# A change to a kernel

A Trainium2 kernel in raw Bass. Each change is traced through the code before it is run; then its result is given, and at the end why.

## The inputs

From the reference program:

~~~python
kernel_name = 'mk_xattn_ffn_d1_seqx_r8_32c9e2'
~~~

The reference program's inputs, by name, type and shape:

~~~text
x: float32 [8, 256, 128]
ctx_1024: float32 [8, 64, 128]
L0_xattn_Wq: float32 [128, 128]
L0_xattn_bq: float32 [128]
L0_xattn_Wk: float32 [128, 128]
L0_xattn_bk: float32 [128]
L0_xattn_Wv: float32 [128, 128]
L0_xattn_bv: float32 [128]
L0_xattn_Wo: float32 [128, 128]
L0_xattn_bo: float32 [128]
L0_ffn_norm1_w: float32 [128]
L0_ffn_norm2_w: float32 [128]
L0_ffn_Wq: float32 [128, 128]
L0_ffn_Wdkv: float32 [64, 128]
L0_ffn_Wuk: float32 [128, 64]
L0_ffn_Wuv: float32 [128, 64]
L0_ffn_Wo: float32 [128, 128]
L0_ffn_ln_g: float32 [64]
L0_ffn_ln_b: float32 [64]
L0_ffn_gate_w: float32 [4, 128]
L0_ffn_gate_b: float32 [4]
L0_ffn_W1: float32 [4, 512, 128]
L0_ffn_b1: float32 [4, 512]
L0_ffn_W2: float32 [4, 128, 512]
L0_ffn_b2: float32 [4, 128]
~~~

## The kernel

This version passes the check below. Parts that the changes do not touch are left out, as marked.

~~~python
from contextlib import ExitStack
import concourse.bass as bass
import numpy as np
from concourse import mybir
F32 = mybir.dt.float32
F16 = mybir.dt.float16
BF16 = mybir.dt.bfloat16
I32 = mybir.dt.int32
ALU = mybir.AluOpType
ACT = mybir.ActivationFunctionType
AX_X = mybir.AxisListType.X
P = 128
B, T, D = 8, 256, 128
S = 64
TT = T // P
NT = B * TT
PAIRS = B // 2
LN_EPS, RMS_EPS = 1e-5, 1e-6
TOPK = 11
WARM = 8
GAIN = 64.0
LOWEST = -3.0e38
WKT, WVT, WQB, WO, BKV, CTX, BO = 0, 128, 256, 385, 513, 515, 1027
PACK1 = BO + D
H, DH, L = 16, 8, 64
SCALE = float(DH) ** -0.5
SROWS = 4 * DH + 1
RING = 4
CHUNK = 2 * (T + P)
UNITS = H // 2
MAXU = 3 * H // 4
WQ, WQR, WDKV, WOF, N1, N2, ROPE = 0, 128, 256, 320, 448, 449, 450
WUK, WUKR, WUV, LNG, LNB = 962, 1090, 1218, 1346, 1347
PACK2 = 1348
E, HID = 4, 512
HK = HID // P
REGION = TT * B + 1
SLOTS = NT + E - 1
RING3 = 4
ROW = 2 * D + 1
NOWHERE = 2 * NT * P
# ... lines 42 to 45 left out
def build(nc, x, pack1, dft_x, dft_k, inv, pack2, pack3, pack4, sorted_rows, out):
    with ExitStack() as ctx:
        def sb(name, shape, dt=F32):
            return ctx.enter_context(nc.sbuf_tensor(name, shape, dt))
        def sem(name):
            return ctx.enter_context(nc.semaphore(name))
        PS = ctx.enter_context(nc.psum_tensor("PS", [P, 8, 512], F32))
        X = sb("X", [P, NT, D])
        XB = sb("XB", [P, NT, D])
        XN = sb("XN", [P, NT, D])
# ... lines 56 to 78 left out
        def tiles(a, par, g):
            return a[:].rearrange("p (g a c h) d -> p g c a (h d)", a=2, c=2, h=TT)[:, g, par]
# ... lines 81 to 111 left out
        EX = [PS[:, 2 * n:2 * n + 2, :].rearrange("p a b -> p (a b)") for n in range(2)]
        AV = PS[:, 6, :]
        def blocks(a, first):
            return bass.AP(a.tensor, a.offset + first, [list(a.ap[0]), [P * H // 2, 2 * TT], [P + DH, H // 2], [1, DH]])
        MISC = PS[:, 7, :]
        def tile_of(a, b, t=0, n=1):
            return a[:].rearrange("p n d -> p (n d)")[:, bass.ds(b * T + t * P, n * P)]
        ones_ok, ones_in = sem("ones_ok"), sem("ones_in")
# ... lines 120 to 124 left out
        blank = sb("blank", [P, ROW])
        rows = sb("rows", [P, 2, TT, ROW])
        sq = sb("sq", [P, TT, P], BF16)
        ssq = sb("ssq", [P, TT])
        sqe = sb("sqe", [P, TT])
        rr = sb("rr", [P, TT])
        dot = sb("dot", [P, TT, E, D], BF16)
        logit = sb("logit", [P, TT, E])
        lead = sb("lead", [P, TT, 1])
        tied = sb("tied", [P, TT, E])
# ... lines 135 to 137 left out
        pos = sb("pos", [P, 2, TT], I32)
# ... lines 139 to 156 left out
        def view(*shape):
            nonlocal used
            n = int(np.prod(shape))
            used += n
            names = "abc"[:len(shape)]
            dims = {c: m for c, m in zip(names, shape)}
            return late[:, used - n:used].rearrange(f"p ({' '.join(names)}) -> p {' '.join(names)}", **dims)
# ... lines 164 to 166 left out
        w3_in, w3_ok, w4_in, w4_ok, blank_ok = (sem(n) for n in ("w3_in", "w3_ok", "w4_in", "w4_ok", "blank_ok"))
        ssq_ok, sqe_ok, rr_ok, xs_ok, rows_ok, logit_ok, choice, hit_ok, place_pe, place_ok, pos_ok, cum_ok = (
            sem(n) for n in ("ssq_ok", "sqe_ok", "rr_ok", "xs_ok", "rows_ok", "logit_ok", "choice", "hit_ok",
                             "place_pe", "place_ok", "pos_ok", "cum_ok"))
        sent, pad_in = [sem("sent0"), sem("sent1")], sem("pad_in")
        total_pe, table, slots_ok = sem("total_pe"), sem("table"), sem("slots_ok")
        srt_in = [sem(f"srt_in{k}") for k in range(RING3)]
# ... lines 174 to 188 left out
        sc_pe, exp_ok, mask_ok, av_pe = sem("sc_pe"), sem("exp_ok"), sem("mask_ok"), sem("av_pe")
        rec_ok, attn_ok, fin_pe, x2_ok, vst_ok = (sem(n) for n in (
            "rec_ok", "attn_ok", "fin_pe", "x2_ok", "vst_ok"))
        av_sb, nbias_ok = sem("av_sb"), sem("nbias_ok")
        x_in = [sem(f"x_in{c}") for c in range(4)]
# ... lines 194 to 204 left out
        def table_of(eng, table, first, n, most):
            return nc.values_load_multi_w_load_instructions(
                table[0:1, bass.ds(first, n)], engines=[eng.engine], min_val=0, max_val=most,
                skip_runtime_bounds_check_because="the table's entries are made from counts of tokens")[1]
        def hidden_tile(c):
            return w3[:, W1:W1 + E * HID].rearrange("p (e c k) -> p e c k", e=E, c=HK)[:, :, c]
        def by_expert(a):
            return a[:].rearrange("p (e k) -> p e k", e=E)
        def group(q, ahead):
            return RING3 + ahead if not isinstance(q, int) or q == 0 else SLOTS % RING3
        def later(s, n):
            return not isinstance(s, int) or s + n < SLOTS
        def has(b):
            return not isinstance(b, int) or 0 <= b < B
        def steps(eng, first, last):
            for i in range(first, 2):
                yield i, i % 2
            with eng.Fori(1, 3) as pair:
                yield 2 * pair, 0
                yield 2 * pair + 1, 1
            for i in range(6, last + 1):
                yield i, i % 2
        def slots(eng):
            for k in range(RING3):
                yield 0, k
            with eng.Fori(1, SLOTS // RING3) as q:
                for k in range(RING3):
                    yield q, k
            for k in range(SLOTS % RING3):
                yield SLOTS // RING3, k
        def early(i):
            return isinstance(i, int) and i < 0
        def wait(eng, s, value):
            if not isinstance(value, int) or value > 0:
                eng.wait_ge(s, value)
        def settle(eng, b):
            if not isinstance(b, int):
                eng.sem_inc(settled, 1)
        def stack(sp, b, par):
            wait(sp, sc_pe, UNITS * (b - 1))
            settle(sp, b)
            for n, done, dst in ((0, q_ok, qs), (1, k_ok, ks)):
                sp.wait_ge(done, b + 1)
                settle(sp, b)
                for c in range(4):
                    part = c // 2 if n == 0 else c % 2
                    sp.dma_start(dst[DH * c:DH * c + DH, par, :, :], parts[:, n, part, :]).then_inc(stack_in, 16)
        def m_row(sp, b, par, half):
            sp.wait_ge(m_neg, 2 * b + half + 1)
            settle(sp, b)
            wait(sp, sc_pe, UNITS * (b - 1))
            settle(sp, b)
            sp.dma_start(qs[4 * DH:SROWS, par, 8 * half:8 * half + 8, :], mneg[:, half, :]).then_inc(m_in[half], 16)
        def pad(eng, half):
            eng.wait_ge(slots_ok, 1)
            for at in table_of(eng, pad_at, half * E // 2, E // 2, (REGION * E - 1) * P):
                eng.dma_start(sorted_rows[bass.ds(at, P)], blank[:]).then_inc(pad_in, 16)
        @block.sync
        def _(sp):
# ... lines 264 to 286 left out
            for n in range(2):
                sp.wait_ge(sent[n], 16 * NT // 2)
            sp.wait_ge(pad_in, 16 * (E + E - 1))
            sp.wait_ge(slots_ok, 4)
            for q, k in slots(sp):
                s = RING3 * q + k
                at = sp.value_load(slot_row[0:1, bass.ds(s, 1)], min_val=0, max_val=(REGION * E + E - 2) * P)
                if not isinstance(q, int) or q:
                    sp.wait_ge(yT_pe, s - RING3 + 1)
                    sp.wait_ge(res_ok, s - RING3 + 1)
# ... lines 297 to 300 left out
        def negate(act, b, half):
            act.wait_ge(m_pe, 2 * b + half + 1)
            wait(act, m_in[half], 16 * b)
            act.activation(mneg[:, half, :], MISC[0:H // 2, 0:T], ACT.Copy, scale=-1.0).then_inc(m_neg, 1)
        def high_half(act, b, n, total, high):
            act.wait_ge(total, b + 1)
            wait(act, stack_in, 128 * b)
            act.activation(parts[:, n, 0, :], qk[:], ACT.Copy).then_inc(high, 1)
        def scaled(act, b):
            act.wait_ge(nbias_ok, b + 1)
            wait(act, prep_pe, 6 * b - 5)
            settle(act, b)
            for t in range(TT):
                act.activation(hs[:, t, :], tile_of(X, b, t), ACT.Identity, bias=nbias[:, 1, t:t + 1],
                               scale=ars[:, 1, t:t + 1]).then_inc(hs_ok, 1)
        def prep_act(act, b, u):
            if u == 3:
                act.wait_ge(prep_pe, 6 * b + 1)
                act.activation(hT[:], MISC[:, 0:T], ACT.Copy).then_inc(hT_sb, 1)
                for t in range(TT):
                    act.activation(tile_of(XN, b, t), tile_of(X, b, t), ACT.Identity, bias=nbias[:, 0, t:t + 1],
                                   scale=ars[:, 0, t:t + 1]).then_inc(xn1_ok, 1)
            if u == 4:
# ... lines 324 to 335 left out
        def _(act):
# ... lines 337 to 359 left out
            for i, par in steps(act, -2, 9):
                for u in range(UNITS):
# ... lines 362 to 367 left out
                    if u == 0 and has(i - 2):
                        b = i - 2
                        act.wait_ge(rr_ok, b + 1)
                        wait(act, sent[par], 16 * (b - par))
                        settle(act, b)
                        for t in range(TT):
                            act.activation(rows[:, par, t, 0:D], tile_of(XN, b, t), ACT.Copy,
                                           scale=rr[:, t:t + 1]).then_inc(rows_ok, 1)
                    if u == 1 and has(i):
                        negate(act, i, 1)
                    if u == 1 and has(i - 1):
# ... lines 379 to 381 left out
                        act.activation(avs[:], AV, ACT.Copy).then_inc(av_sb, 1)
                    if u == 7 and early(i) and not has(i + 1):
                        scaled(act, i + 3)
                    if u == 2 and has(i + 1):
# ... lines 386 to 388 left out
                        act.activation(blocks(vst[:, 1 - par], 0),
                                       MISC[:, 0:T].rearrange("p (n h d) -> p n h d", n=2 * TT, h=H // 2),
                                       ACT.Copy).then_inc(v_sb, 1)
                    if u == 2 and has(i + 2) and not (early(i) and has(i + 1)):
                        scaled(act, i + 2)
                    if has(i + 2):
                        prep_act(act, i + 2, u)
                    if u == 6 and has(i + 1):
                        negate(act, i + 1, 0)
                    if u == (6 if has(i) else 1) and has(i - 1):
                        b = i - 1
                        act.wait_ge(x2_ok, b + 1)
                        wait(act, sqe_ok, b)
                        settle(act, b)
                        for t in range(TT):
                            act.activation(sq[:, t, :], tile_of(XN, b, t), ACT.Square,
                                           accum_out=ssq[:, t:t + 1]).then_inc(ssq_ok, 1)
            pad(act, 1)
            def high_features(s, par):
                act.wait_ge(yT_pe, s + 1)
                wait(act, hid_pe, 2 * s - 2)
                act.activation(yh[:, par, :], PS[:, 0, 0:P], ACT.Copy).then_inc(yh_ok, 1)
            def relus(s, par, at):
                act.wait_ge(hid_pe, 2 * s + 1)
                wait(act, out_pe, s - 1)
                settle(act, s)
                for c in range(HK // 2):
                    act.activation(hT3[:, par, c], PS[:, 1 + 2 * par, P * c:P * c + P], ACT.Relu,
                                   bias=w3[:, B1:B1 + E * HK][:, bass.ds(at, HK)][:, c:c + 1]).then_inc(relu_ok[0], 1)
# ... lines 418 to 430 left out
        def mask(pool, n, u):
            p = probs[:, u % RING, :]
            pool.wait_ge(exp_ok, n + 1)
            settle(pool, n)
            for blocks in (p[:, 0:2 * T].rearrange("p (h q) -> p h q", h=2)[:, :, 0:P],
                           p[:, 2 * T:CHUNK].rearrange("p (h q) -> p h q", h=2)):
                pool.affine_select(out=blocks, in_=blocks, compare_op=ALU.is_ge, fill=0.0, base=0,
                                   pattern=[[0, 2], [1, P]], channel_multiplier=-1).then_inc(mask_ok, 1)
        @block.gpsimd
        def _(pool):
# ... lines 441 to 475 left out
            pool.memset(blank[:, 0:2 * D], 0.0).then_inc(blank_ok, 1)
            pool.wait_ge(w2_in, 16)
            pool.wait_ge(w3_in, 16)
            pool.tensor_copy(blank[:, 2 * D:ROW], w3[:, TOKEN + NT:TOKEN + NT + 1]).then_inc(blank_ok, 1)
            pool.tensor_scalar(w3[:, W1:W1 + E * HID], w3[:, W1:W1 + E * HID], w2[:, N2:N2 + 1], GAIN,
                               ALU.mult, ALU.mult).then_inc(w3_ok, 1)
            pool.tensor_scalar(w3[:, B1:B1 + E * HK], w3[:, B1:B1 + E * HK], GAIN, None, ALU.mult).then_inc(w3_ok, 1)
            pool.wait_ge(w4_in, 16)
            gate = w4[:, GATE:GATE + E * D].rearrange("p (e d) -> p e d", e=E)
            pool.tensor_tensor(gate, gate, w4[:, N2ROW:N2ROW + D].rearrange("p (e d) -> p e d", e=1).broadcast_to(
                [P, E, D]), ALU.mult).then_inc(w4_ok, 1)
            for c in range(HK):
                pool.wait_ge(w1_halves, HK + c)
                pool.tensor_tensor(by_expert(w1l[c]), hidden_tile(c), by_expert(w1h[c]), ALU.subtract).then_inc(
                    w1_halves, 1)
            for i, par in steps(pool, -2, 9):
                for u in range(UNITS):
                    if has(i):
                        mask(pool, UNITS * i + u, u)
                    if (u == 0 and has(i + 2) and not (early(i) and has(i + 1))) or (u == 3 and early(i) and not has(i + 1)):
                        b = i + 2 if u == 0 else i + 3
                        pool.wait_ge(a_aggr, TT * (b + 1))
                        wait(pool, hs_ok, TT * b)
                        wait(pool, xn1_ok, TT * b)
                        settle(pool, b)
                        pool.tensor_scalar(aeps[:, 0, :], amv[:, :, 1], LN_EPS, None, ALU.add).then_inc(a_eps, 1)
                        pool.tensor_scalar(aeps[:, 1, :], amv[:, :, 1], 1.0 + RMS_EPS, LN_EPS * RMS_EPS,
                                           ALU.mult, ALU.add).then_inc(a_eps, 1)
                        pool.wait_ge(a_eps, 2 * b + 2)
                        pool.tensor_tensor(ars[:], aeps[:], half[:, 0:2 * TT].rearrange("p (a b) -> p a b", b=TT),
                                           ALU.pow).then_inc(a_rstd, 1)
                    if u == 4 and has(i + 2):
                        b = i + 2
                        pool.wait_ge(l_aggr, TT * (b + 1))
                        wait(pool, latn_ok, TT * b)
                        settle(pool, b)
                        pool.tensor_scalar(leps[:], lmv[:, :, 1], LN_EPS, None, ALU.add).then_inc(l_eps, 1)
                        pool.wait_ge(l_eps, b + 1)
                        pool.tensor_tensor(lrs[:], leps[:], half[:, 0:TT], ALU.pow).then_inc(l_rstd, 1)
                    if u == (7 if has(i) else 0) and has(i - 1):
                        b = i - 1
                        pool.wait_ge(ssq_ok, TT * b + TT)
                        wait(pool, rr_ok, b)
                        settle(pool, b)
                        pool.tensor_scalar(sqe[:], ssq[:], 1.0 / D, RMS_EPS, ALU.mult, ALU.add).then_inc(sqe_ok, 1)
                        pool.wait_ge(sqe_ok, b + 1)
                        wait(pool, rows_ok, TT * b)
                        settle(pool, b)
                        pool.tensor_tensor(rr[:], sqe[:], half[:, 0:TT], ALU.pow).then_inc(rr_ok, 1)
                    if u == (7 if has(i) else 0) and has(i - 1):
                        b, n = i - 1, 1 - par
                        pool.wait_ge(x2_ok, b + 1)
                        wait(pool, sent[n], 16 * (b - n))
                        settle(pool, b)
                        for t in range(TT):
                            pool.tensor_tensor(rows[:, n, t, D:2 * D], tile_of(X, b, t), tile_of(XN, b, t),
                                               ALU.add).then_inc(xs_ok, 1)
                        pool.tensor_copy(rows[:, n, :, 2 * D], w3[:, bass.ds(TT * b + TOKEN, TT)]).then_inc(xs_ok, 1)
                    if u == (6 if has(i) else 4) and has(i - 2):
                        b = i - 2
                        pool.wait_ge(pos_ok, b + 1)
                        pool.wait_ge(xs_ok, (TT + 1) * (b + 1))
                        settle(pool, b)
                        for t in range(TT):
                            pool.indirect_dma_start(sorted_rows, bass.IndirectOffsetOnAxis(ap=pos[:, par, t:t + 1], axis=0),
                                                    rows[:, par, t, :], None).then_inc(sent[par], 16)
            pool.wait_ge(slots_ok, 4)
            def residual(q, k):
                s = RING3 * q + k
                at = pool.value_load(slot_b[0:1, bass.ds(s, 1)], min_val=0, max_val=D * (E - 1))
                pool.wait_ge(srt_in[k], 16 * (q + 1))
                wait(pool, fin_ok, s - RING3 + 1)
                settle(pool, s)
                pool.tensor_tensor(res[:, k, :], srt[:, k, D:2 * D], w4[:, B2:B2 + E * D][:, bass.ds(at, D)],
                                   ALU.add).then_inc(res_ok, 1)
            residual(0, 0)
            residual(0, 1)
            for q, k in slots(pool):
                s, par = RING3 * q + k, k % 2
                if later(s, 2):
                    residual(q + (k + 2) // RING3, (k + 2) % RING3)
                pool.wait_ge(fin_ok, s + 1)
                settle(pool, s)
                pool.indirect_dma_start(out.rearrange("b t d -> (b t) d"),
                                        bass.IndirectOffsetOnAxis(ap=where[:, k:k + 1], axis=0), fin[:, k, :],
                                        None, bounds_check=NT * P - 1, oob_is_err=False).then_inc(put[par], 16)
        def scores(pe, b, par, u):
            n = UNITS * b + u
            if u == 0:
                pe.wait_ge(m_in[0], 16 * (b + 1))
            if u == 4:
                pe.wait_ge(m_in[1], 16 * (b + 1))
            wait(pe, exp_ok, n - 1)
            for j in range(2):
                pe.matmul(EX[u % 2][:, T * j:T * j + T], ks[:, par, 2 * u + j, 0:P],
                          qs[:, par, 2 * u + j, :], start=True, stop=True)
            for j in range(2):
                ins = pe.matmul(EX[u % 2][:, 2 * T + P * j:2 * T + P * j + P], ks[:, par, 2 * u + j, P:T],
                                qs[:, par, 2 * u + j, P:T], start=True, stop=True)
            ins.then_inc(sc_pe, 1)
        def weigh(pe, b, par, u):
            n = UNITS * b + u
            pe.wait_ge(mask_ok, 2 * n + 2)
            if u == 0:
                wait(pe, av_sb, b)
                pe.wait_ge(v_sb, b + 1)
            for j in range(2):
                h = 2 * u + j
                out = AV[:, T * (h // 8):T * (h // 8) + T]
                pe.matmul(out, vst[:, par, 0, h, :], probs[:, u % RING, T * j:T * j + T], start=(h % 8 == 0),
# ... lines 586 to 589 left out
        def maxima(pe, b, par, v):
# ... lines 591 to 595 left out
            g, r = v // 3, v % 3
            rows = 4 * DH
            if r < 2:
                for j in range(2):
                    h = 4 * g + 2 * r + j
                    pe.matmul(bank[:, T * j:T * j + T], qs[0:rows, par, h, P:T], ks[0:rows, par, h, :],
                              start=(j == 0), stop=False, skip_group_check=True)
                ins = pe.matmul(bank.rearrange("p (h k) -> p h k", h=2)[:, :, P:T], identb[:], causal[:, 0:2, :],
                                start=False, stop=True, skip_group_check=True)
            else:
                for j in range(4):
                    h = 4 * g + j
                    pe.matmul(bank[:, P * j:P * j + P], qs[0:rows, par, h, 0:P], ks[0:rows, par, h, 0:P],
                              start=(j == 0), stop=False, skip_group_check=True)
                ins = pe.matmul(bank, identb[:], causal[:].rearrange("p a b -> p (a b)"),
                                start=False, stop=True, skip_group_check=True)
            ins.then_inc(max_pe, 1)
        def turn_maxima(pe, b, par, half):
# ... lines 614 to 618 left out
            elif has(b + 1):
                pe.wait_ge(k_tmp, b + 2)
            else:
                pe.wait_ge(m_neg, 2 * b + 1)
            for t in range(TT):
                ins = pe.transpose(MISC[0:H // 2, P * t:P * t + P], mx[:, par, t, 8 * half:8 * half + 8], ident[:])
            ins.then_inc(m_pe, 1)
        def finish(pe, b):
# ... lines 627 to 631 left out
            elif has(b + 1):
                pe.wait_ge(m_neg, 2 * b + 4)
            else:
                pe.wait_ge(place_ok, b - 1)
            for t in range(TT):
# ... lines 637 to 639 left out
        def places(pe, b):
            pe.wait_ge(hit_ok, b + 1)
            wait(pe, cum_ok, TT * b)
            if has(b + 1):
                pe.wait_ge(x2_ok, b + 2)
            else:
                pe.wait_ge(place_ok, b)
            settle(pe, b)
            for t in range(TT):
                o = MISC[:, E * t:E * t + E]
# ... lines 650 to 654 left out
        def values(pe, b):
            pe.wait_ge(k_tmp, b + 1)
            wait(pe, m_neg, 2 * b)
            for t in range(TT):
                ins = pe.matmul(MISC[:, P * t:P * t + P], latT[:, P * t:P * t + P], w2[0:L, WUV:WUV + P],
                                start=True, stop=True)
            ins.then_inc(prep_pe, 1)
        def prep_pe_step(pe, b, n):
# ... lines 663 to 678 left out
            if n == 3:
# ... lines 680 to 682 left out
                elif has(b - 3):
                    pe.wait_ge(x2_ok, b - 2)
                else:
                    pe.wait_ge(q_tmp, b + 1)
                settle(pe, b)
                for t in range(TT):
                    ins = pe.transpose(MISC[0:L, P * t:P * t + P], latn[:, t, :], ident[:])
# ... lines 690 to 697 left out
        def _(pe):
# ... lines 699 to 710 left out
            for par in range(2):
                rows = slice(S * par, S * par + S)
                for f in range(2):
                    pe.matmul(PS[:, 4 + 2 * par + f, :].rearrange("p (a b) -> p a b", b=P),
                              fk[rows, P * f:P * f + P], kqv[rows, :, 0:P],
                              start=True, stop=True).then_inc(kdft_pe, 1)
            pe.wait_ge(fx_in, 16)
            for par in range(2):
                for f in range(2):
                    for h in range(TT):
                        pe.wait_ge(xn_ok, NT)
                        ins = pe.matmul(PS[:, 2 * par + f, :].rearrange("p (a b) -> p a b", b=P),
                                        fx[:, h, P * f:P * f + P],
                                        XN[:].rearrange("p (a c h) d -> p c h a d", c=2, h=2)[:, par, h],
                                        start=(h == 0), stop=(h == TT - 1))
                    ins.then_inc(xdft_pe, 1)
# ... lines 727 to 736 left out
            for b in range(B):
                pe.wait_ge(circ_in[b], 16)
                rows = slice(S * (b % 2), S * (b % 2) + S)
                for h in range(TT):
                    at = T * (b // 2 % 2) + P * h
                    ins = pe.matmul(PS[:, 2 * (b % 2) + b // 4, at:at + P], circ[rows, b // 2, P * h:P * h + P],
                                    kqv[rows, b // 2, 129:257], start=True, stop=True)
                ins.then_inc(x1_pe, 1)
            pe.wait_ge(ids, 4)
# ... lines 746 to 750 left out
            for i, par in steps(pe, -2, 9):
                for u in range(UNITS):
# ... lines 753 to 768 left out
                    if u == 4 and has(i + 2):
                        prep_pe_step(pe, i + 2, 2)
                    if u == 1 and has(i - 1) and not has(i):
                        finish(pe, i - 1)
                    if u == (5 if has(i) else 3) and has(i - 2):
                        places(pe, i - 2)
                    if u == 6 and has(i + 1):
                        turn_maxima(pe, i + 1, 1 - par, 0)
                    if u in (2, 3, 6) and has(i + 2) and not has(i):
                        prep_pe_step(pe, i + 2, u - 2)
                    if u >= 2 and has(i + 1):
# ... lines 780 to 785 left out
            def turn_rows(q, k):
                s = RING3 * q + k
                pe.wait_ge(srt_in[k], 16 * (q + 1))
                wait(pe, yl_ok, s)
                pe.transpose(PS[:, 0, 0:P], srt[:, k, 0:D], ident[:]).then_inc(yT_pe, 1)
            def hidden(s, par, c, at):
                o = PS[:, 1 + 2 * par + c // 2, P * (c % 2):P * (c % 2) + P]
                high, low = w1h[c][:, bass.ds(at, P)], w1l[c][:, bass.ds(at, P)]
                pe.matmul(o, high, yh[:, par, :], start=True, stop=False)
                pe.matmul(o, high, yl[:, par, :], start=False, stop=False)
                ins = pe.matmul(o, low, yh[:, par, :], start=False, stop=True)
                if c % 2:
                    ins.then_inc(hid_pe, 1)
# ... lines 799 to 826 left out
        def norm(dve, c):
            dve.wait_ge(rstd_ok, c + 1)
            for t in range(4 * c, 4 * c + 4):
                dve.tensor_scalar(XN[:, t, :], X[:, t, :], mv[:, t, 0:1], rstd[:, t, 1:2],
                                  ALU.subtract, ALU.mult).then_inc(xn_ok, 1)
        def rotate(dve, b, filled, tmp, total):
            dve.wait_ge(prep_pe, filled)
            dve.tensor_tensor(rope[:], MISC, w2[:, ROPE:ROPE + 512], ALU.mult).then_inc(tmp, 1)
            dve.wait_ge(tmp, b + 1)
            dve.tensor_tensor(qk[:], rope[:, 0:T], rope[:, T:2 * T], ALU.add).then_inc(total, 1)
            dve.wait_ge(total, b + 1)
        def low_half(dve, b, n, high, done):
            wait(dve, stack_in, 128 * b)
            dve.wait_ge(high, b + 1)
            dve.tensor_tensor(parts[:, n, 1, :], qk[:], parts[:, n, 0, :], ALU.subtract).then_inc(done, 1)
        def prep_dve(dve, b, u):
            if u == 0:
                for t in range(TT):
                    dve.bn_stats(ast[:, t, :], tile_of(X, b, t)).then_inc(a_stats, 1)
                for t in range(TT):
                    dve.wait_ge(a_stats, TT * b + t + 1)
                    settle(dve, b)
                    dve.bn_aggr(amv[:, t, :], ast[:, t, :]).then_inc(a_aggr, 1)
            if u == 1:
                dve.wait_ge(a_rstd, b + 1)
                wait(dve, hs_ok, TT * b)
                wait(dve, xn1_ok, TT * b)
                dve.scalar_tensor_tensor(out=nbias[:], in0=amv[:, :, 0:1].rearrange("p t a -> p a t").broadcast_to(
                    [P, 2, TT]), scalar=-1.0, in1=ars[:], op0=ALU.mult, op1=ALU.mult).then_inc(nbias_ok, 1)
            if u == 4:
                dve.wait_ge(lat_sb, b + 1)
                for t in range(TT):
                    dve.bn_stats(lst[:, t, :], lat[:, t, :]).then_inc(l_stats, 1)
                for t in range(TT):
                    dve.wait_ge(l_stats, TT * b + t + 1)
                    settle(dve, b)
                    dve.bn_aggr(lmv[:, t, :], lst[:, t, :]).then_inc(l_aggr, 1)
            if u == 4:
                rotate(dve, b, 6 * b + 3, q_tmp, q_sum)
            if u == 5:
                dve.wait_ge(l_rstd, b + 1)
                for t in range(TT):
                    dve.tensor_scalar(latn[:, t, :], lat[:, t, :], lmv[:, t, 0:1], lrs[:, t:t + 1],
                                      ALU.subtract, ALU.mult).then_inc(latn_ok, 1)
            if u == 7:
                rotate(dve, b, 6 * b + 5, k_tmp, k_sum)
        def normalize(dve, b, parts_of):
            for c in parts_of:
                dve.wait_ge(av_sb, b + 1)
                dve.reciprocal(rec[:, P * c:P * c + P], avs[P // 2:P, P * c:P * c + P]).then_inc(rec_ok, 1)
            for c in parts_of:
                dve.wait_ge(rec_ok, 4 * b + c + 1)
                wait(dve, fin_pe, b)
                n, at = c // 2, P * (c % 2)
                dve.tensor_tensor(attnT[64 * n:64 * n + 64, at:at + P], avs[0:P // 2, P * c:P * c + P],
                                  rec[:, P * c:P * c + P], ALU.mult).then_inc(attn_ok, 1)
        def row_max(dve, b, par, v):
            dve.wait_ge(max_pe, MAXU * b + v + 1)
            bank = PS[:, 4 + v % 2, :]
            g, r = v // 3, v % 3
            if r < 2:
                dve.tensor_reduce(mx[:, par, 1, 4 * g + 2 * r:4 * g + 2 * r + 2],
                                  bank.rearrange("p (h k) -> p h k", h=2), AX_X, ALU.max).then_inc(max_ok, 1)
            else:
                dve.tensor_reduce(mx[:, par, 0, 4 * g:4 * g + 4],
                                  bank.rearrange("p (h k) -> p h k", h=4), AX_X, ALU.max).then_inc(max_ok, 1)
        def score(dve, b, par):
            dve.wait_ge(rows_ok, TT * b + TT)
            for t in range(TT):
                for e in range(E):
                    dve.scalar_tensor_tensor(out=dot[:, t, e], in0=rows[:, par, t, 0:D], scalar=1.0,
                                             in1=w4[:, GATE + D * e:GATE + D * e + D], op0=ALU.mult, op1=ALU.mult,
                                             accum_out=logit[:, t, e:e + 1]).then_inc(logit_ok, 1)
        def choose(dve, b):
            row = lambda at: w4[:, at:at + E].rearrange("p (t e) -> p t e", t=1).broadcast_to([P, TT, E])
            dve.wait_ge(logit_ok, TT * E * (b + 1))
            dve.tensor_tensor(logit[:], logit[:], row(GB), ALU.add).then_inc(choice, 1)
            dve.wait_ge(choice, 5 * b + 1)
            dve.tensor_reduce(lead[:], logit[:], AX_X, ALU.max).then_inc(choice, 1)
            dve.wait_ge(choice, 5 * b + 2)
            dve.tensor_tensor(tied[:], logit[:], lead[:].broadcast_to([P, TT, E]), ALU.is_equal).then_inc(choice, 1)
            dve.wait_ge(choice, 5 * b + 3)
            dve.tensor_tensor(tied[:], tied[:], row(RANK), ALU.mult).then_inc(choice, 1)
            dve.wait_ge(choice, 5 * b + 4)
            dve.tensor_reduce(lead[:], tied[:], AX_X, ALU.max).then_inc(choice, 1)
            dve.wait_ge(choice, 5 * b + 5)
            wait(dve, cum_ok, TT * b)
            dve.tensor_tensor(hit[:], row(RANK), lead[:].broadcast_to([P, TT, E]), ALU.is_equal).then_inc(hit_ok, 1)
        def rank(dve, b, par):
            dve.wait_ge(place_pe, b + 1)
            dve.tensor_tensor(place[:], MISC[:, 0:TT * E].rearrange("p (t e) -> p t e", t=TT), hit[:],
                              ALU.mult).then_inc(place_ok, 1)
            dve.wait_ge(hit_ok, b + 1)
            for t in range(TT):
                wait(dve, cum_ok, TT * b + t)
                dve.tensor_tensor(cum[:], cum[:], hit[:, t, :], ALU.add).then_inc(cum_ok, 1)
            dve.wait_ge(place_ok, b + 1)
            with nc.allow_low_precision(reason="row numbers are whole"):
                dve.tensor_reduce(pos[:, par, :].rearrange("p (t e) -> p t e", e=1), place[:], AX_X,
                                  ALU.add).then_inc(pos_ok, 1)
        @block.vector
        def _(dve):
            for c in range(4):
                dve.wait_ge(x_in[c], 16)
                for t in range(4 * c, 4 * c + 4):
                    dve.bn_stats(bst[:, t, :], X[:, t, :]).then_inc(stats_a, 1)
                for t in range(4 * c, 4 * c + 4):
                    dve.wait_ge(stats_a, t + 1)
                    dve.bn_aggr(mv[:, t, :], bst[:, t, :]).then_inc(stats_b, 1)
                if c == 0:
                    dve.wait_ge(w1_in, 16)
                    for n in range(2):
                        dve.tensor_copy(bkv[:, n, :], w1[:, BKV + n:BKV + n + 1].broadcast_to([P, P])).then_inc(
                            bias_rows, 1)
                    dve.wait_ge(fold_pe, 1)
                    dve.tensor_copy(mn[:], PS[:, 4, 0:257]).then_inc(fold_sb, 1)
                if c == 1:
                    dve.wait_ge(fold_pe, 2)
                    dve.tensor_copy(biasbc[:], PS[:, 5, 0:257]).then_inc(fold_sb, 1)
                    norm(dve, 0)
                    dve.wait_ge(fold_sb, 2)
                    for n in range(PAIRS):
                        dve.wait_ge(kqv_pe, n + 1)
                        dve.tensor_tensor(kqv[:, n, :], PS[:, n, 0:257], biasbc[:], ALU.add).then_inc(kqv_sb, 1)
                if c > 1:
                    norm(dve, c - 1)
            norm(dve, 3)
            dve.wait_ge(kqv_sb, PAIRS)
            dve.wait_ge(consts, 3)
            for par in range(2):
                part = slice(S * par, S * par + S)
                dve.tensor_copy(kb[part, :, par:par + 1], kqv[part, :, P:P + 1]).then_inc(kqv_sb, 1)
            for n in range(4):
                dve.wait_ge(xdft_pe, n + 1)
                dve.wait_ge(kdft_sb, n + 1)
                dve.tensor_tensor(prod[:, n, :], PS[:, n, :], kd[:, n, :], ALU.mult).then_inc(prod_ok, 1)
                dve.wait_ge(prod_ok, n + 1)
                dve.tensor_reduce(cross[:, n % 2, :, n // 2:n // 2 + 1], prod[:, n, :].rearrange("p (a b) -> p a b", b=P),
                                  AX_X, ALU.add).then_inc(cross_ok, 1)
            dve.wait_ge(w2_in, 16)
            dve.tensor_scalar(w2[:, WQ:WDKV + L], w2[:, WQ:WDKV + L], w2[:, N1:N1 + 1], None,
                              ALU.mult).then_inc(w2_ok, 1)
            dve.wait_ge(ids, 3)
            dve.tensor_copy(identb[:], ident[:]).then_inc(w2_ok, 1)
            dve.memset(top[:, 16:24], LOWEST).then_inc(topk, 1)
            dve.wait_ge(mean_pe, 1)
            dve.tensor_copy(mean[:], PS[0:B, 4, 0:T]).then_inc(topk, 1)
            dve.wait_ge(topk, 2)
            dve.max(top[:, 0:8], mean[:]).then_inc(topk, 1)
            dve.wait_ge(topk, 3)
            dve.tensor_scalar(tot[:, 0:1], top[:, 0:1], -1.0, None, ALU.mult).then_inc(topk, 1)
            dve.match_replace(work[:, 0, :], top[:, 0:8], mean[:], LOWEST).then_inc(topk, 1)
            dve.wait_ge(topk, 5)
            dve.max(top[:, 8:16], work[:, 0, :]).then_inc(topk, 1)
            dve.wait_ge(topk, 6)
            dve.tensor_copy(top[:, 16:16 + TOPK - 8], top[:, 8:8 + TOPK - 8]).then_inc(topk, 1)
            dve.wait_ge(topk, 7)
            dve.match_replace(work[:, 0, :], top[:, 16:24], work[:, 0, :], LOWEST).then_inc(topk, 1)
            dve.wait_ge(topk, 8)
            dve.wait_ge(mean_exp, 1)
            dve.scalar_tensor_tensor(out=work[:, 0, :], in0=work[:, 0, :], scalar=0.99 * LOWEST, in1=work[:, 1, :],
                                     op0=ALU.is_le, op1=ALU.mult, accum_out=tot[:, 1:2]).then_inc(topk, 1)
            dve.wait_ge(topk, 9)
            dve.reciprocal(tot[:, 2:3], tot[:, 1:2]).then_inc(topk, 1)
            dve.wait_ge(topk, 10)
            dve.tensor_scalar(soft[:].rearrange("p (a b) -> p a b", a=2), work[:, 0:1, :].broadcast_to([B, 2, T]),
                              tot[:, 2:3], None, ALU.mult).then_inc(soft_ok, 1)
            dve.wait_ge(xb_ok, NT)
            for n in range(4):
                par, g = n % 2, n // 2
                dve.wait_ge(x1_pe, 4 * g + 3 + par)
                dve.tensor_tensor(tiles(X, par, g), PS[:, 2 * par + g, :].rearrange("p (a d) -> p a d", d=T),
                                  tiles(XB, par, g), ALU.add).then_inc(x1_ok, 1)
                if n == 0:
                    dve.wait_ge(x1_ok, 1)
                    prep_dve(dve, 0, 0)
                if n == 1:
                    prep_dve(dve, 0, 1)
            dve.wait_ge(w4_ok, 3 + E + 1)
            dve.wait_ge(x1_ok, 4)
            for i, par in steps(dve, -2, 9):
                for u in range(UNITS):
                    if u == (5 if has(i) else 1) and has(i - 1):
                        b = i - 1
                        dve.wait_ge(fin_pe, b + 1)
                        dve.wait_ge(xn1_ok, TT * (b + 1))
                        dve.tensor_tensor(tile_of(XN, b, 0, TT), MISC[:, 0:T], tile_of(XN, b, 0, TT),
                                          ALU.add).then_inc(x2_ok, 1)
                    if has(i + 2) and u == 0 and not early(i):
                        prep_dve(dve, i + 2, 0)
                    if has(i - 1) and not has(i) and u == 0:
                        normalize(dve, i - 1, range(4))
                    if u == 0 and has(i - 2):
                        score(dve, i - 2, par)
                    if u == (0 if has(i) else 2) and has(i - 2):
                        choose(dve, i - 2)
                    if has(i + 2) and u == 1 and not early(i):
                        prep_dve(dve, i + 2, 1)
                    if u == 3 and has(i + 3) and not has(i + 1):
                        prep_dve(dve, i + 3, 0)
                    if has(i - 1) and has(i) and 1 <= u <= 4:
                        normalize(dve, i - 1, [u - 1])
                    if has(i + 2) and u >= 2:
                        prep_dve(dve, i + 2, u)
                    if u == 6 and has(i + 3) and not has(i + 1):
                        prep_dve(dve, i + 3, 1)
                    if u == (5 if has(i) else 3) and has(i - 2):
                        rank(dve, i - 2, par)
                    if u == 7 and has(i + 2) and not has(i):
                        low_half(dve, i + 2, 1, k_hi, k_ok)
                    if u >= 2 and has(i + 1):
                        row_max(dve, i + 1, 1 - par, 2 * (u - 2))
                        row_max(dve, i + 1, 1 - par, 2 * (u - 2) + 1)
                    if u == 4 and has(i + 2):
                        low_half(dve, i + 2, 0, q_hi, q_ok)
                    if u == 7 and has(i + 2) and has(i):
                        low_half(dve, i + 2, 1, k_hi, k_ok)
            dve.wait_ge(total_pe, 1)
            flat_of = lambda a: a.rearrange("p (e n) -> p e n", n=1)
            edges = w4[0:1, EDGE:EDGE + E * NT].rearrange("p (e n) -> p e n", e=E)
            dve.tensor_tensor(full[:], flat_of(MISC[0:1, 0:E]).broadcast_to([1, E, NT]), edges,
                              ALU.is_gt).then_inc(table, 1)
            dve.tensor_copy(pad_at[:], MISC[0:1, 0:E]).then_inc(slots_ok, 1)
            dve.wait_ge(table, 1)
            dve.tensor_reduce(flat_of(count[:]), full[:], AX_X, ALU.add).then_inc(table, 1)
            dve.wait_ge(table, 2)
            dve.tensor_scalar(shift[:], count[:], -1.0, float(REGION), ALU.mult, ALU.add).then_inc(table, 1)
            dve.tensor_copy(ends[:, 0:1], count[:, 0:1]).then_inc(table, 1)
            for e in range(1, E):
                dve.wait_ge(table, 3 + e)
                dve.tensor_tensor(ends[:, e:e + 1], ends[:, e - 1:e], count[:, e:e + 1], ALU.add).then_inc(table, 1)
            dve.wait_ge(table, 3 + E)
            slot = w4[0:1, SLOT:SLOT + SLOTS]
            across = lambda a: a.rearrange("p (n e) -> p n e", n=1).broadcast_to([1, SLOTS, E])
            dve.tensor_tensor(beyond[:], slot.rearrange("p (n e) -> p n e", e=1).broadcast_to([1, SLOTS, E]),
                              across(ends[:]), ALU.is_ge).then_inc(table, 1)
            dve.wait_ge(table, 4 + E)
            dve.tensor_tensor(skip[:], beyond[:], across(shift[:]), ALU.mult).then_inc(table, 1)
            dve.tensor_reduce(chosen[:].rearrange("p (n e) -> p n e", e=1), beyond[:, :, 0:E - 1], AX_X,
                              ALU.add).then_inc(table, 1)
            dve.wait_ge(table, 5 + E)
            dve.tensor_reduce(base[:].rearrange("p (n e) -> p n e", e=1), skip[:], AX_X, ALU.add).then_inc(table, 1)
            dve.wait_ge(table, 6 + E)
            dve.tensor_scalar(slot_b[:], chosen[:], float(D), None, ALU.mult).then_inc(slots_ok, 1)
            dve.tensor_scalar(slot_h[:], chosen[:], float(HK), None, ALU.mult).then_inc(slots_ok, 1)
            dve.wait_ge(table, 7 + E)
            dve.scalar_tensor_tensor(out=slot_row[:], in0=base[:], scalar=float(P), in1=w4[0:1, SLOTP:SLOTP + SLOTS],
                                     op0=ALU.mult, op1=ALU.add).then_inc(slots_ok, 1)
            def low_features(s, par):
                dve.wait_ge(yh_ok, s + 1)
                wait(dve, hid_pe, 2 * s - 2)
                dve.tensor_tensor(yl[:, par, :], PS[:, 0, 0:P], yh[:, par, :], ALU.subtract).then_inc(yl_ok, 1)
            def relus(s, par, at):
                dve.wait_ge(hid_pe, 2 * s + 2)
                wait(dve, out_pe, s - 1)
                for c in range(HK // 2, HK):
                    dve.tensor_scalar(hT3[:, par, c], PS[:, 2 + 2 * par, P * (c % 2):P * (c % 2) + P],
                                      w3[:, B1:B1 + E * HK][:, bass.ds(at, HK)][:, c:c + 1], 0.0, ALU.add,
                                      ALU.max).then_inc(relu_ok[1], 1)
            dve.wait_ge(slots_ok, 4)
            columns = table_of(dve, slot_h, 0, 1, HK * (E - 1))
            def numbers(q, k):
                dve.wait_ge(srt_in[k], 16 * (q + 1))
                wait(dve, put[k % 2], 32 * q - 16 + 16 * (k // 2) if not isinstance(q, int) or q else 0)
                dve.tensor_copy(where[:, k:k + 1], srt[:, k, 2 * D:ROW]).then_inc(where_ok, 1)
            for s in range(3):
# ... lines 1093 to 1096 left out
            for q, k in slots(dve):
# ... lines 1098 to 1108 left out
                dve.scalar_tensor_tensor(out=fin[:, k, :], in0=PS[:, 5 + par, 0:D], scalar=1.0 / GAIN,
                                         in1=res[:, k, :], op0=ALU.mult, op1=ALU.add).then_inc(fin_ok, 1)
def fourier():
    t, f = np.arange(T), np.arange(T // 2)
# ... lines 1113 to 1123 left out
def rotation():
    half = DH // 2
    freq = (1.0 / 10000.0 ** (np.arange(half, dtype=np.float32) / np.float32(half))).astype(np.float32)
    ang = (np.arange(T, dtype=np.float32)[:, None] * freq[None]).astype(np.float32)
    cos, sin = np.cos(ang), np.sin(ang)
    return (np.repeat(np.concatenate([cos, cos], 1).T, H, 0), np.repeat(np.concatenate([-sin, sin], 1).T, H, 0))
def kernel(**inputs):
# ... lines 1131 to 1136 left out
    pack1 = np.concatenate([xa("Wk").T, xa("Wv").T, xa("Wq").T, xa("bq")[:, None], xa("Wo"), xa("bk")[:, None],
                            xa("bv")[:, None], ctx_t, np.broadcast_to(xa("bo"), (P, D))], 1)
    rows = np.arange(D).reshape(H, DH)
    by_feature, partner = rows.T.reshape(D), np.roll(rows, DH // 2, axis=1).T.reshape(D)
    low = np.concatenate([ff("Wuk")[by_feature].T, ff("Wuk")[partner].T, ff("Wuv").T, ff("ln_g")[:, None],
                          ff("ln_b")[:, None]], 1)
# ... lines 1143 to 1159 left out
    aps = {k: nc.dram_tensor(k, v.shape, mybir.dt.from_np(v.dtype), kind="ExternalInput").ap()
           for k, v in arrays.items()}
    out = nc.dram_tensor("out", (B, T, D), F32, kind="ExternalOutput").ap()
    sorted_rows = nc.dram_tensor("sorted_rows", ((REGION * E + E - 1) * P, ROW), F32, kind="Internal").ap()
# ... lines 1164 to 1167 left out
~~~

## The check

Each version is built for the chip and then run in the instruction-level simulator with its race detector on. The run must end, and the outputs must be finite and agree with the reference within bounds. A version can fail by a data race, a semaphore race, a deadlock, NaN or inf, wrong values, a read of memory that it has not written, or a refusal by the build. The simulator fills memory that was never written with NaN and refuses most reads of bytes that still belong to an earlier tile.

## Change 1, to the kernel above

~~~diff
--- before.py
+++ after.py
@@ -520,6 +520,7 @@
                         pool.tensor_scalar(sqe[:], ssq[:], 1.0 / D, RMS_EPS, ALU.mult, ALU.add).then_inc(sqe_ok, 1)
                         pool.wait_ge(sqe_ok, b + 1)
                         wait(pool, rows_ok, TT * b)
+                        wait(pool, choice, 6 * b)
                         settle(pool, b)
                         pool.tensor_tensor(rr[:], sqe[:], half[:, 0:TT], ALU.pow).then_inc(rr_ok, 1)
                     if u == (7 if has(i) else 0) and has(i - 1):
@@ -535,6 +536,7 @@
                         b = i - 2
                         pool.wait_ge(pos_ok, b + 1)
                         pool.wait_ge(xs_ok, (TT + 1) * (b + 1))
+                        pool.wait_ge(rows_ok, TT * (b + 1))
                         settle(pool, b)
                         for t in range(TT):
                             pool.indirect_dma_start(sorted_rows, bass.IndirectOffsetOnAxis(ap=pos[:, par, t:t + 1], axis=0),
@@ -891,25 +893,31 @@
                 dve.tensor_reduce(mx[:, par, 0, 4 * g:4 * g + 4],
                                   bank.rearrange("p (h k) -> p h k", h=4), AX_X, ALU.max).then_inc(max_ok, 1)
         def score(dve, b, par):
-            dve.wait_ge(rows_ok, TT * b + TT)
+            dve.wait_ge(x2_ok, b + 1)
+            wait(dve, choice, 6 * b)
+            settle(dve, b)
             for t in range(TT):
                 for e in range(E):
-                    dve.scalar_tensor_tensor(out=dot[:, t, e], in0=rows[:, par, t, 0:D], scalar=1.0,
+                    dve.scalar_tensor_tensor(out=dot[:, t, e], in0=tile_of(XN, b, t), scalar=1.0,
                                              in1=w4[:, GATE + D * e:GATE + D * e + D], op0=ALU.mult, op1=ALU.mult,
                                              accum_out=logit[:, t, e:e + 1]).then_inc(logit_ok, 1)
         def choose(dve, b):
             row = lambda at: w4[:, at:at + E].rearrange("p (t e) -> p t e", t=1).broadcast_to([P, TT, E])
             dve.wait_ge(logit_ok, TT * E * (b + 1))
+            dve.wait_ge(rr_ok, b + 1)
+            dve.tensor_tensor(logit[:], logit[:], rr[:].rearrange("p (t e) -> p t e", e=1).broadcast_to([P, TT, E]),
+                              ALU.mult).then_inc(choice, 1)
+            dve.wait_ge(choice, 6 * b + 1)
             dve.tensor_tensor(logit[:], logit[:], row(GB), ALU.add).then_inc(choice, 1)
-            dve.wait_ge(choice, 5 * b + 1)
+            dve.wait_ge(choice, 6 * b + 2)
             dve.tensor_reduce(lead[:], logit[:], AX_X, ALU.max).then_inc(choice, 1)
-            dve.wait_ge(choice, 5 * b + 2)
+            dve.wait_ge(choice, 6 * b + 3)
             dve.tensor_tensor(tied[:], logit[:], lead[:].broadcast_to([P, TT, E]), ALU.is_equal).then_inc(choice, 1)
-            dve.wait_ge(choice, 5 * b + 3)
+            dve.wait_ge(choice, 6 * b + 4)
             dve.tensor_tensor(tied[:], tied[:], row(RANK), ALU.mult).then_inc(choice, 1)
-            dve.wait_ge(choice, 5 * b + 4)
+            dve.wait_ge(choice, 6 * b + 5)
             dve.tensor_reduce(lead[:], tied[:], AX_X, ALU.max).then_inc(choice, 1)
-            dve.wait_ge(choice, 5 * b + 5)
+            dve.wait_ge(choice, 6 * b + 6)
             wait(dve, cum_ok, TT * b)
             dve.tensor_tensor(hit[:], row(RANK), lead[:].broadcast_to([P, TT, E]), ALU.is_equal).then_inc(hit_ok, 1)
         def rank(dve, b, par):
@@ -921,6 +929,7 @@
                 wait(dve, cum_ok, TT * b + t)
                 dve.tensor_tensor(cum[:], cum[:], hit[:, t, :], ALU.add).then_inc(cum_ok, 1)
             dve.wait_ge(place_ok, b + 1)
+            wait(dve, sent[par], 16 * (b - par))
             with nc.allow_low_precision(reason="row numbers are whole"):
                 dve.tensor_reduce(pos[:, par, :].rearrange("p (t e) -> p t e", e=1), place[:], AX_X,
                                   ALU.add).then_inc(pos_ok, 1)
@@ -1016,9 +1025,11 @@
                         prep_dve(dve, i + 2, 0)
                     if has(i - 1) and not has(i) and u == 0:
                         normalize(dve, i - 1, range(4))
+                    if u == 0 and has(i - 2) and has(i - 1):
+                        score(dve, i - 2, par)
+                    if u == 1 and has(i - 1) and not has(i):
+                        score(dve, i - 1, 1 - par)
                     if u == 0 and has(i - 2):
-                        score(dve, i - 2, par)
-                    if u == (0 if has(i) else 2) and has(i - 2):
                         choose(dve, i - 2)
                     if has(i + 2) and u == 1 and not early(i):
                         prep_dve(dve, i + 2, 1)
~~~

### Trace

1. The hunks in order.
- Pool rr: adds `wait(pool, choice, 6 * b)` before `rr` is rewritten.
- Pool scatter: adds `pool.wait_ge(rows_ok, TT * (b + 1))`.
- `score`: reads `tile_of(XN, b, t)` instead of `rows`. The `rows_ok` wait becomes `x2_ok`, `choice` and `settle`.
- `choose`: one more multiply, `logit` by `rr` [P,TT] broadcast over E. It waits on `rr_ok`, and `choice` goes from 5 to 6 increments per batch.
- `rank`: adds `wait(dve, sent[par], 16 * (b - par))` before `pos[:, par, :]`.
- DVE loop: `score` and `choose` get new call conditions.

2. Which trips call what? `steps` yields -2 to 1 as integers, 2 to 5 through `Fori`, then 6 to 9. `has` is true for loop expressions.
- `score(i - 2, par)` at u=0 needs `has(i - 2) and has(i - 1)`: i=2..8, so b=0..6.
- `score(i - 1, 1 - par)` at u=1 needs `has(i - 1) and not has(i)`: only i=8, so b=7. In the `Fori`, `not has(i)` is false.
- `choose(i - 2)` at u=0: i=2..9, so b=0..7.
Each batch is scored once and chosen once, in the order score(6), choose(6), score(7), choose(7).

3. Is XN of batch b complete when scored? The add `tensor_tensor(tile_of(XN, b, 0, TT), MISC..., ...).then_inc(x2_ok, 1)` runs at i=b+1, u=5, and for b=7 at i=8, u=1. In the u=1 body it stands above the new score(7). For b=0, score at i=2 waits `x2_ok` ≥ 1. For b=4, at i=6, it waits for 5. For b=7, at i=8, it waits for 8. Program order alone would not suffice, since the Trainium skill's VectorE page says a same-engine read after write needs a semaphore; `dve.wait_ge(x2_ok, b + 1)` supplies it. Other printed users of this finished tile (Square, the rows scaling, the pool add) only read it.

4. Can score(b) overwrite `logit` while choose(b-1) still reads it? The six increments of choose(b-1) end at 6b with the last `lead` reduction, and each step waits for the one before. The last reader of `logit` is the `is_equal`, increment four. `wait(dve, choice, 6 * b)` covers it: 6 for b=1, 42 for b=7. `dot` is also reused, and choose(b-1) has waited for all 8(b) `logit_ok` increments by then. Closed.

5. The new numbering inside `choose`: multiply gives 6b+1, the bias add waits for 6b+1 and gives 6b+2, the max waits for 6b+2 and gives 6b+3, `is_equal` waits for 6b+3, the RANK multiply for 6b+4, the second max for 6b+5, and `hit` for 6b+6. For b=0 the values are 1 to 6 and for b=7 they are 43 to 48. No use of the old multiple of 5 remains in the printed text. All increments come from one engine in a chain, so no wait can be met by other increments.

6. Is `rr` right when choose reads it? Pool writes it with `.then_inc(rr_ok, 1)` at i=b+1, u=7 (b=7: i=8, u=0). `dve.wait_ge(rr_ok, b + 1)` orders the read. The overwrite by batch b waits for `rows_ok` TT*b (ACT readers) and now `choice` 6b, which lies past the multiply of b-1. Both sides close. The operand `rr[:].rearrange("p (t e) -> p t e", e=1).broadcast_to([P, TT, E])` has the same shape as `lead[:]` broadcast; both inputs are SBUF fp32 from partition 0.

7. What did the removed `rows_ok` wait also order?
- `pos`: rows(b) waits for `sent[par]`, so the old path kept rank(b) from overwriting `pos[:, par, :]` under the scatter of b-2. Each earlier batch of that parity adds 32, so (b-par)/2*32 = 16(b-par). For b=2 it is 32 and for b=7, par=1, it is 96. The new wait in `rank` uses exactly this.
- The scatter took `rows[..., 0:D]` as ready through `pos_ok`. The new `rows_ok` wait states it: b=0 needs 2, b=7 needs 16.
- ACT overwriting `rows[..., 0:D]` needed DVE's old read finished. DVE reads it no more; the DMA reader is covered by `sent`.

8. Does any other DVE write lean on that wait? `nbias` waits for `hs_ok` and `xn1_ok`; `parts` waits for `stack_in`; `attnT` waits for `fin_pe`; `latn` waits for `l_rstd`; `mx` follows `max_pe`, and matmuls complete in program order by the Trainium skill's TensorE page. `hit` is rewritten after rank(b-1) has waited for `place_pe` b. For MISC, `places` waits for `hit_ok` and `x2_ok` (or `place_ok`). The dropped wait covered ACT work up to u=0 of that trip and what ACT had waited for by then, while x2 of that trip comes at u=5 and waits for `fin_pe`. The unprinted part of `finish` and `turn_maxima` is not altered.

9. Can the new waits form a cycle? In a middle trip, i=4: DVE u=0 choose(2) waits `rr_ok` 3, made by pool at i=3, u=7. Pool at i=4, u=7 waits `choice` 18, made by choose(2) at DVE u=0. Rank(2) waits `sent[0]` 32, from the pool's scatter at i=2. All edges go back. First: pool at i=1 has b=0, so the `choice` wait is skipped.

10. The tail. At i=8, DVE u=0: normalize(7), score(6) with `x2_ok` 7 from i=7, choose(6) with `rr_ok` 7 from pool i=7, u=7. Pool i=8, u=0: rr(7) waits `ssq_ok` 16, `rows_ok` 14 and `choice` 42. ACT does rows(6) at u=0 (needs `rr_ok` 7), then Square of 7 at u=1 after `x2_ok` 8. DVE gives x2(7) at u=1, after choose(6), which does not need rr(7). Then rank(6) at u=3 and the scatter of 6 at pool u=4. At i=9, choose(7) waits `rr_ok` 8, already reachable, and `cum_ok` 14 from rank(6). PE places(7) follows at u=3 with `hit_ok` 8 and `place_ok` 7. No cycle appears.

11. Values. Formerly sum((XN*rr)*gate), now rr*sum(XN*gate), before the same GB add. rr is one number per token, so the algebra agrees; only fp32 rounding moves, and a near tie could in principle choose another expert. Identical gate rows with equal GB entries still give identical logits, so exact ties of that kind stay exact. That leaves a small, data-dependent risk.

12. Build legality. `tile_of(XN, b, t)` with a loop expression is already a DVE operand in the x2 add and in `bn_stats`. Two waits without `settle`, as in `choose` and `rank`, stand elsewhere on DVE (`latn` and `nbias` paths use several waits), and semaphores rather than `settle` carry the order. No space is added.

13. The riskiest new access is the early rewrite of `pos[:, par, :]` under an open scatter, closed by `wait(dve, sent[par], 16 * (b - par))`. Next is rewriting `rr` under the new DVE read, closed by `wait(pool, choice, 6 * b)`. No fault was found; the forecast is a pass, with rounding of near-tied logits the remaining doubt.

Verdict before the run: it passes the check (chance of passing: 88 in 100).

### Result

The version passed the check.

## Why change 1 passed

A near version failed with a data race:

~~~text
RaceCondition: Single-core race (core 0)
WRITE(pos) without proper synchronization with prior op READ(pos) that updates sent1 to 80, but this WRITE only waited on sent1 >= 64.
Prior Instruction I-1885 :  PL DMACopy out=[dt.float32@sorted_rows_set:[[257, 9088], [1, 257]]] in=[dt.float32@rows_set+514:[[1028, 128], [1, 257]], dt.int32@pos_set+2:[[4, 128], [1, 1]], R[Pool_last_index_1883]] queue=qPoolDynamic mode=Copy oob_is_err=True cce_op=AluOpType.bypass single_packet=False ant_dge_precooked=False  update:S[sent1]+=16
[cut]
~~~

From that version to this one:

~~~diff
--- before.py
+++ after.py
@@ -930,4 +930,5 @@
                 dve.tensor_tensor(cum[:], cum[:], hit[:, t, :], ALU.add).then_inc(cum_ok, 1)
             dve.wait_ge(place_ok, b + 1)
+            wait(dve, sent[par], 16 * (b - par))
             with nc.allow_low_precision(reason="row numbers are whole"):
                 dve.tensor_reduce(pos[:, par, :].rearrange("p (t e) -> p t e", e=1), place[:], AX_X,
~~~

The change could most easily have broken at `pos[:, par, :]`. Before it, `score` waited for `rows_ok`. ACT produces that after `wait(act, sent[par], 16 * (b - par))`, so `rank` could not overwrite row numbers that an earlier scatter was still reading. With the new `score` reading XN, that path is gone, and `wait(dve, sent[par], 16 * (b - par))` replaces it.

The near version differs only by lacking this line. In its message, `pos_set+2` and `rows_set+514` are parity 1, t = 0. Each odd batch adds 32 to `sent1`, so batches 1 and 3 bring it to 64 and batch 5's first scatter to 80. The unordered WRITE is therefore likely `rank` for b=7, which needs 16 * (7 - 1) = 96.

In earlier trips ACT scales `rows` at u=0 before its `av_sb` copy, and `normalize` waits on `av_sb` before `rank`. At i=9 `normalize` is not called, so b=7 likely loses that incidental order.

The deciding rule comes from the message and the code: an engine's rewrite must be ordered after the completion of the DMA that reads the bytes, here by a wait for its full count. The Trainium skill's DMA page agrees that only the full increment shows a DMA is complete.

On a chip. No chip run of this version is shown, and a pass in the simulator leaves that open.

The trace in hindsight. The forecast was right. Step 7 decided it: it found the order lost for `pos` and recounted 96 for b=7. Step 8 is false in "x2 of that trip comes at u=5": at i=8 it comes at u=1, and at i=9 there is none. Step 12 is false in "`latn` and `nbias` paths use several waits": `latn` has one, `dve.wait_ge(l_rstd, b + 1)`, while `nbias` has three. Step 12 is also wrong to name `bn_stats` as a user of `tile_of(XN, b, t)`: it reads `tile_of(X, b, t)`, and the x2 add is the printed DVE use of `tile_of` on XN before the change. The pass settles step 11's near-tie doubt for the inputs checked, and steps 9 and 10 on deadlock. Step 8 covered MISC partly through the left-out lines of `finish` and `turn_maxima`, which the change does not alter.

To carry over. When a consumer is moved to another input and its semaphore wait goes, list every buffer that the wait also protected through its producer's own waits, and check the last trips, where incidental ordering from other work disappears.
